# A change to a kernel

A Trainium2 kernel in Tile. Each change is traced through the code before it is run; then its result is given, and at the end why.

## The inputs

The reference program's inputs, by name, type and shape:

~~~text
x: float32 [4096, 512]
adj: int32 [4096, 4096]
L0_gnn_WQ: float32 [512, 512]
L0_gnn_WK: float32 [512, 512]
L0_gnn_WV: float32 [512, 512]
L0_gnn_we: float32 [1, 64]
L0_gnn_be: float32 [1]
L1_gnn_W_self: float32 [512, 512]
L1_gnn_b_self: float32 [512]
L1_gnn_W_nb: float32 [512, 512]
L1_gnn_b_nb: float32 [512]
L1_gnn_W_comb: float32 [1024, 512]
L1_gnn_b_comb: float32 [512]
~~~

## The kernel

This version passes the check below. Parts that the changes do not touch are left out, as marked.

~~~python
from contextlib import ExitStack
import concourse.bass as bass
import concourse.tile as tile
from concourse import mybir
from concourse.bass import ds, ts
from concourse.masks import make_identity
from concourse._compat import with_exitstack
F32 = mybir.dt.float32
BF16 = mybir.dt.bfloat16
I32 = mybir.dt.int32
AF = mybir.ActivationFunctionType
ALU = mybir.AluOpType
AX = mybir.AxisListType
PSUM = bass.MemoryType.PSUM
DRAM = bass.MemoryType.DRAM
P = 128
D = 512
NC = D // P
H = 8
HD = D // H
EPS = 1e-5
NEG = -1.0e30
FLOOR = -1.0e29
TIE = -(2.0**-25)
def layernorm(nc, pool, x, xn, n):
    st = pool.tile([P, n, 6], F32, tag="ln_st", name="ln_st")
    mv = pool.tile([P, n, 2], F32, tag="ln_mv", name="ln_mv")
# ... lines 28 to 30 left out
    v = pool.tile([P, n], F32, tag="ln_v", name="ln_v")
    nc.vector.tensor_scalar(v, mv[:, :, 1], EPS, None, ALU.add)
    s = pool.tile([P, n], F32, tag="ln_s", name="ln_s")
    nc.scalar.activation(s, v, AF.Sqrt)
    r = pool.tile([P, n], F32, tag="ln_r", name="ln_r")
    nc.vector.reciprocal(r, s)
    c = pool.tile([P, n], F32, tag="ln_c", name="ln_c")
# ... lines 38 to 45 left out
def split3(nc, pool, src, d1, d2, d3, shape):
    nc.scalar.copy(d1, src)
    r = pool.tile(shape, F32, tag="split_r", name="split_r")
    nc.vector.tensor_tensor(r, src, d1, ALU.subtract)
    nc.scalar.copy(d2, r)
    nc.vector.tensor_tensor(d3, r, d2, ALU.subtract)
# ... lines 52 to 69 left out
):
    nc = tc.nc
    N = x.shape[0]
    KT = N // P
    TB = 4
    NB = KT // TB
    CH = 512
    NCH = N // CH
    HALF = N // 2
    G8 = 8
    NG = KT // G8
    GPH = NG // 2
    QCH = 1024
    dram = ctx.enter_context(tc.tile_pool(name="dram", bufs=1, space=DRAM))
    qT_d = dram.tile([2, KT, P, 2, P], F32, tag="qT_d", name="qT_d")
    kT_d = dram.tile([2, P, N], F32, tag="kT_d", name="kT_d")
    vS_d = dram.tile([P, KT, 4, 3, HD], BF16, tag="vS_d", name="vS_d")
    mT_d = dram.tile([KT, P, KT, P], BF16, tag="mT_d", name="mT_d")
    x1_d = dram.tile([N, D], F32, tag="x1_d", name="x1_d")
    cpool = ctx.enter_context(tc.tile_pool(name="const", bufs=1))
    ident = cpool.tile([P, P], F32, tag="ident", name="ident")
    make_identity(nc, ident)
    identb = cpool.tile([P, P], BF16, tag="identb", name="identb")
    nc.vector.tensor_copy(identb, ident)
    deg = cpool.tile([P, KT, N // QCH], F32, tag="deg", name="deg")
    with ExitStack() as l0:
        rpool = l0.enter_context(tc.tile_pool(name="resident", bufs=1))
        kT = rpool.tile([P, 2, N], F32, tag="kT", name="kT")
        vS = rpool.tile([P, KT, 4, 3, HD], BF16, tag="vS", name="vS")
        e_all = rpool.tile([P, KT, H], F32, tag="e_all", name="e_all")
        with ExitStack() as pa:
            wp = pa.enter_context(tc.tile_pool(name="w", bufs=1))
            ap = pa.enter_context(tc.tile_pool(name="a", bufs=2))
            pst = pa.enter_context(tc.tile_pool(name="pst", bufs=2, space=PSUM))
            psm = pa.enter_context(tc.tile_pool(name="psm", bufs=4, space=PSUM))
            pse = pa.enter_context(tc.tile_pool(name="pse", bufs=1, space=PSUM))
            def load_x(b):
                xt = ap.tile([P, TB, D], F32, tag="xt", name="xt")
                nc.sync.dma_start(
                    xt, x[ds(b * TB * P, TB * P), :].rearrange("(t p) f -> p t f", p=P)
                )
                return xt
            nxt = load_x(0)
            ws = []
            for name, w in (("wq", wqT), ("wk", wkT), ("wv", wvT)):
                t = wp.tile([P, NC, D], F32, tag=name, name=name)
# ... lines 116 to 118 left out
            web = wp.tile([P, 2], F32, tag="web", name="web")
# ... lines 120 to 124 left out
            beb = wp.tile([P, 1], F32, tag="beb", name="beb")
            nc.gpsimd.dma_start(beb, be.rearrange("(o d) -> o d", o=1).to_broadcast([P, 1]))
            for b in range(NB):
# ... lines 128 to 130 left out
                xn = ap.tile([P, TB, D], F32, tag="xn", name="xn")
                layernorm(nc, ap, xt, xn, TB)
                hT = ap.tile([P, NC, TB * P], F32, tag="hT", name="hT")
                for t in range(TB):
                    pt = pst.tile([P, NC, P], F32, tag="pt", name="pt")
# ... lines 136 to 138 left out
                qst = ap.tile([P, NC, TB * P], F32, tag="qst", name="qst")
                kst = ap.tile([P, 2, TB * P], F32, tag="kst", name="kst")
                for w_s, isq in ((wq_s, True), (wk_s, False)):
                    for e in range(NC):
                        pm = psm.tile([P, TB * P], F32, tag="pm", name="pm")
# ... lines 144 to 165 left out
                vst = ap.tile([P, TB, 4, 3, HD], BF16, tag="vst", name="vst")
                for t in range(TB):
                    pm = psm.tile([P, H, HD], F32, tag="pm", name="pv")
# ... lines 169 to 183 left out
                    pe = pse.tile([P, H], F32, tag="pe", name="pe")
# ... lines 185 to 196 left out
        with ExitStack() as pb:
            bp = pb.enter_context(tc.tile_pool(name="b", bufs=2))
            b3 = pb.enter_context(tc.tile_pool(name="b3", bufs=3))
            ps_s = pb.enter_context(tc.tile_pool(name="ps_s", bufs=2, space=PSUM))
            ps_t = pb.enter_context(tc.tile_pool(name="ps_t", bufs=2, space=PSUM))
            ps_a = pb.enter_context(tc.tile_pool(name="ps_a", bufs=2, space=PSUM))
            def load_tile(g, qt):
                qT = bp.tile([P, 2, P], F32, tag="qT", name="qT")
                nc.sync.dma_start(qT, qT_d[g, qt])
                xg = bp.tile([P, 2 * P], F32, tag="xg", name="xg")
                nc.sync.dma_start(xg, x[ts(qt, P), ts(g, 2 * P)])
                am = bp.tile([P, N], BF16, tag="am", name="am")
                for j in range(N // QCH):
                    at = b3.tile([P, QCH], I32, tag="adj", name="adj")
# ... lines 211 to 215 left out
            def mask_out(qt, am):
                for j in range(N // QCH):
                    mk = bp.tile([P, QCH], BF16, tag="mk", name="mk")
# ... lines 219 to 222 left out
                    pt = ps_t.tile([P, G8, P], BF16, tag="pt", name="ptm")
                    for i in range(G8):
                        nc.tensor.transpose(pt[:, i, :], mk[:, ts(i, P)], identb)
                    mT = bp.tile([P, G8, P], BF16, tag="mT", name="mT")
                    nc.scalar.copy(mT, pt)
                    nc.gpsimd.dma_start(mT_d[qt, :, ts(j, G8), :], mT)
            def compare(u, s, hf):
                S, m = u["S"][s], u["m"][s]
                hd = b3.tile([P, HALF], BF16, tag="hd", name="hd")
                nc.vector.tensor_scalar(
                    hd, S[:, ts(hf, HALF)], m[:, 1:2], TIE, ALU.subtract, ALU.is_ge
                )
                u["hd"][s, hf] = hd
            def scores(u, j):
                g, qt, pr = u["at"]
                for s in range(2):
                    pss = ps_s.tile([P, CH], F32, tag=f"ps{s}", name=f"ps{s}")
# ... lines 240 to 269 left out
            def transposed(u, k):
                s, gi = divmod(k, NG)
                hd = u["hd"][s, gi // GPH]
                pt = ps_t.tile([P, G8, P], BF16, tag="pt", name="pt")
                for i in range(G8):
                    nc.tensor.transpose(
                        pt[:, i, :], hd[:, ts((gi % GPH) * G8 + i, P)], identb
                    )
                hT = b3.tile([P, G8, P], BF16, tag="hdT", name="hdT")
                if k % 2 == 0:
                    nc.scalar.copy(hT, pt)
                else:
                    nc.vector.tensor_copy(hT, pt)
                return hT
            def values(u, k, hT):
                g, qt, pr = u["at"]
                s, gi = divmod(k, NG)
                if gi == 0:
                    u["av"] = ps_a.tile([P, 3 * HD], F32, tag="av", name="av")
# ... lines 289 to 297 left out
                if gi == NG - 1:
# ... lines 299 to 304 left out
                    if pr == 1 and s == 1:
                        xo = bp.tile([P, 2 * P], F32, tag="xo", name="xo")
# ... lines 307 to 313 left out
            NK = 2 * NG
            for ti in range(len(tiles) + 1):
                for pr in range(2):
                    u = None
                    if ti < len(tiles):
                        g, qt = tiles[ti]
                        if pr == 0:
                            qT, xg, am = loaded
                            o = bp.tile([P, 2 * P], F32, tag="o", name="o")
                        if g == 1 and qt == 0:
                            nc.sync.dma_start(kT[:, pr, :], kT_d[pr])
                        u = {
                            "at": (g, qt, pr), "qT": qT, "xg": xg, "am": am, "o": o,
                            "S": [b3.tile([P, N], F32, tag="S", name="S") for _ in range(2)],
                            "m": [b3.tile([P, 2], F32, tag=f"m{s}", name=f"m{s}") for s in range(2)],
# ... lines 329 to 333 left out
                    for j in range(max(NCH, NK)):
                        if u is not None and j < NCH:
                            scores(u, j)
                        if prev is not None and j < NK:
                            if j == GPH - 1:
                                compare(prev, 1, 0)
# ... lines 340 to 344 left out
                            hT = h1
                        if u is not None and j == NCH // 2 - 1:
                            rowmax(u, 0)
                    if prev is not None:
                        values(prev, NK - 1, hT)
                        pg, pqt, ppr = prev["at"]
                        if (pg, pqt) == (0, KT - 1):
                            nc.sync.dma_start(
                                vS[:, :, 2 * ppr : 2 * ppr + 2], vS_d[:, :, 2 * ppr : 2 * ppr + 2]
                            )
                    if u is not None:
                        rowmax(u, 1)
                        compare(u, 0, 0)
                        compare(u, 0, 1)
                        if pr == 0:
                            if g == 0:
                                mask_out(qt, am)
                        if pr == 0 and ti + 1 < len(tiles):
                            loaded = load_tile(*tiles[ti + 1])
                    prev = u
    with ExitStack() as l1:
        rp = l1.enter_context(tc.tile_pool(name="l1res", bufs=1))
        rdeg = rp.tile([P, KT], F32, tag="rdeg", name="rdeg")
# ... lines 368 to 370 left out
        Gs = rp.tile([P, KT, 3, D], BF16, tag="Gs", name="Gs")
        R = rp.tile([P, KT, D], F32, tag="R", name="R")
        with ExitStack() as pf:
            fp = pf.enter_context(tc.tile_pool(name="fold", bufs=1))
            pst = pf.enter_context(tc.tile_pool(name="pst1", bufs=2, space=PSUM))
            psm = pf.enter_context(tc.tile_pool(name="psm1", bufs=4, space=PSUM))
            wS = fp.tile([P, NC, D], F32, tag="wS", name="wS")
            wN = fp.tile([P, NC, D], F32, tag="wN", name="wN")
            bb = fp.tile([P, D], F32, tag="bb", name="bb")
            nc.sync.dma_start(bb, bcomb.rearrange("(o d) -> o d", o=1).to_broadcast([P, D]))
            with tc.tile_pool(name="foldtmp", bufs=1) as ft:
                for k, (wT, bias, dst) in enumerate(((wselfT, bself, wS), (wnbT, bnb, wN))):
                    wt = ft.tile([P, NC, D], F32, tag="wt", name="wt")
                    nc.sync.dma_start(wt, wT.rearrange("(c p) f -> p c f", p=P))
                    wc = ft.tile([P, NC, D], F32, tag="wc", name="wc")
                    nc.sync.dma_start(wc, wcomb[ts(k, D), :].rearrange("(c p) f -> p c f", p=P))
                    bc = ft.tile([P, NC], F32, tag="bc", name="bc")
                    nc.sync.dma_start(bc, bias.rearrange("(c p) -> p c", p=P))
                    bw = ft.tile([P, NC, P], F32, tag="bw", name="bw")
                    for c in range(NC):
                        nc.vector.tensor_copy(bw[:, c, :], bc[:, c : c + 1].to_broadcast([P, P]))
                    for i in range(NC):
                        pm = psm.tile([P, D], F32, tag="pm", name="pmw")
                        for c in range(NC):
# ... lines 395 to 397 left out
                            )
                        nc.scalar.copy(dst[:, i, :], pm)
                    pm = psm.tile([P, D], F32, tag="pm", name="pmb")
                    for c in range(NC):
# ... lines 402 to 405 left out
            fq = pf.enter_context(tc.tile_pool(name="f2", bufs=2))
            for qt in range(KT):
                xt = fq.tile([P, 1, D], F32, tag="xt", name="xt1")
                nc.sync.dma_start(xt[:, 0, :], x1_d[ts(qt, P), :])
                xn = fq.tile([P, 1, D], F32, tag="xn", name="xn1")
                layernorm(nc, fq, xt, xn, 1)
                pt = pst.tile([P, NC, P], F32, tag="pt", name="pt1")
                for c in range(NC):
                    nc.tensor.transpose(pt[:, c, :], xn[:, 0, ts(c, P)], ident)
                hT = fq.tile([P, NC, P], F32, tag="hT", name="hT1")
                nc.scalar.activation(hT, pt, AF.Relu)
                pg = psm.tile([P, D], F32, tag="pm", name="pg")
                pr_ = psm.tile([P, D], F32, tag="pm", name="pr")
                for dst, w in ((pg, wN), (pr_, wS)):
                    for c in range(NC):
                        nc.tensor.matmul(
                            dst, hT[:, c, :], w[:, c, :], start=(c == 0), stop=(c == NC - 1)
                        )
                split3(nc, fq, pg, Gs[:, qt, 0, :], Gs[:, qt, 1, :], Gs[:, qt, 2, :], [P, D])
                nc.vector.tensor_tensor(R[:, qt, :], pr_, bb, ALU.add)
        with ExitStack() as pc:
            cp = pc.enter_context(tc.tile_pool(name="c", bufs=3))
            psc = pc.enter_context(tc.tile_pool(name="psc", bufs=2, space=PSUM))
            for qt in range(KT):
                mT = cp.tile([P, KT, P], BF16, tag="mT1", name="mT1")
                nc.sync.dma_start(mT, mT_d[qt])
                x1 = cp.tile([P, D], F32, tag="x1", name="x1")
                nc.sync.dma_start(x1, x1_d[ts(qt, P), :])
                pa_ = psc.tile([P, D], F32, tag="agg", name="agg")
                for kt in range(KT):
                    for t in range(3):
                        nc.tensor.matmul(
                            pa_, mT[:, kt, :], Gs[:, kt, t, :],
                            start=(kt == 0 and t == 0), stop=(kt == KT - 1 and t == 2),
                        )
                y = cp.tile([P, D], F32, tag="y", name="y")
                nc.vector.scalar_tensor_tensor(
                    y, pa_, rdeg[:, qt : qt + 1], R[:, qt, :], ALU.mult, ALU.add
                )
                nc.vector.scalar_tensor_tensor(y, y, 0.0, x1, ALU.max, ALU.add)
                nc.gpsimd.dma_start(out[ts(qt, P), :], y)
SEG = 256
NPL = 4096 // SEG
LIST = 24
LEV = 4
BINS = 32
META = 64
M_PEN = LIST
M_DEG = 2 * LIST
M_LN = M_DEG + 1
M_RD = M_LN + 2
ROW = D + META
M_X = ROW
ROWX = ROW + D
CAPS = (24, 15, 14, 13, 12, 12, 12, 11, 11, 11, 10, 10, 10, 10, 9, 9,
        9, 9, 9, 8, 8, 8, 8, 8, 7, 7, 7, 7, 6, 6, 6, 5)
GRP = 4
GMAX = 6
DENSE = 8
MAGIC = 0x5F3759DF
def stats_of(nc, pool, x, mv):
    st = pool.tile([P, 6], F32, tag="st_s", name="st_s")
    nc.vector.bn_stats(st, x)
    nc.vector.bn_aggr(mv, st)
def newton(nc, pool, v, r, n, steps):
    c = pool.tile([P, n], F32, tag="nw_c", name="nw_c")
    for _ in range(steps):
        nc.vector.tensor_tensor(c, r, r, ALU.mult)
        nc.vector.tensor_tensor(c, c, v, ALU.mult)
        nc.vector.tensor_scalar(c, c, -0.5, 1.5, ALU.mult, ALU.add)
        nc.vector.tensor_tensor(r, r, c, ALU.mult)
# ... lines 477 to 479 left out
):
    nc = tc.nc
    N = x.shape[0]
    KT = N // P
    TB = 2
    NB = KT // TB
    dram = ctx.enter_context(tc.tile_pool(name="sdram", bufs=1, space=DRAM))
    K_d = dram.tile([N + P, ROWX], F32, tag="K_d", name="K_d")
    V_d = dram.tile([N * H, HD], F32, tag="V_d", name="V_d")
    G_d = dram.tile([N + P, D], F32, tag="G_d", name="G_d")
    W_d = dram.tile([N, SEG], F32, tag="W_d", name="W_d")
    X1_d = dram.tile([N, D], F32, tag="X1_d", name="X1_d")
    cp = ctx.enter_context(tc.tile_pool(name="sconst", bufs=1))
    ident = cp.tile([P, P], F32, tag="sid", name="sid")
    make_identity(nc, ident)
    identb = cp.tile([P, P], BF16, tag="sidb", name="sidb")
    nc.vector.tensor_copy(identb, ident)
    beb = cp.tile([P, 1], F32, tag="sbe", name="sbe")
    nc.gpsimd.dma_start(beb, be.rearrange("(o d) -> o d", o=1).to_broadcast([P, 1]))
    hio = cp.tile([P, H], F32, tag="hio", name="hio")
    nc.gpsimd.iota(hio, [[1, H]], base=0, channel_multiplier=0, allow_small_or_imprecise_dtypes=True)
    ones = cp.tile([P, P], F32, tag="s1", name="s1")
    nc.vector.memset(ones, 1.0)
    flags = cp.tile([P, KT], F32, tag="flags", name="flags")
    nc.vector.memset(flags, 0.0)
    nfl = [0]
    def flag_col():
        nfl[0] += 1
        return flags[:, nfl[0] - 1 : nfl[0]]
    perm = cp.tile([P, KT], I32, tag="perm", name="perm")
    sidx = cp.tile([P, KT, LIST], I32, tag="sidx", name="sidx")
    smeta = cp.tile([P, KT, 8], F32, tag="smeta", name="smeta")
    cnts = cp.tile([P, KT], F32, tag="cnts", name="cnts")
    wN = cp.tile([P, NC, D], F32, tag="swN", name="swN")
    bb = cp.tile([P, D], F32, tag="sbb", name="sbb")
    wp = ctx.enter_context(tc.tile_pool(name="sw", bufs=1))
    hT = wp.tile([P, KT, NC, P], F32, tag="hT_R", name="hTall")
    ws = {}
    def load_w(name, w, tag):
        t = wp.tile([P, NC, D], F32, tag=tag, name=name)
        nc.sync.dma_start(t, w.rearrange("(c p) f -> p c f", p=P))
        ws[name] = t
    V_w = V_d.rearrange("(n h) d -> n (h d)", h=H)
    def project(dst, h, w):
        for c in range(NC):
            nc.tensor.matmul(dst, h[:, c, :], w[:, c, :], start=(c == 0), stop=(c == NC - 1))
    def values(t, ps, pool, eng):
        pv = ps.tile([P, D], F32, tag="pm", name="pv")
        project(pv, hT[:, t], ws["wv"])
        vs = pool.tile([P, D], F32, tag="gs", name="vs")
        nc.scalar.activation(vs, pv, AF.Copy, scale=1.0 / H)
        eng.dma_start(V_w[ts(t, P), :], vs)
    EARLY_V = 22
    with ExitStack() as pa:
        lp = pa.enter_context(tc.tile_pool(name="sl", bufs=1))
        li = pa.enter_context(ExitStack())
        ap = li.enter_context(tc.tile_pool(name="sa", bufs=2))
        a3 = li.enter_context(tc.tile_pool(name="sa3", bufs=3))
        pst = pa.enter_context(tc.tile_pool(name="spst", bufs=2, space=PSUM))
        psm = pa.enter_context(tc.tile_pool(name="spsm", bufs=3, space=PSUM))
        psw = pa.enter_context(tc.tile_pool(name="spsw", bufs=2, space=PSUM))
        XB = 4
        def load_x(b):
            xt = ap.tile([P, XB, D], F32, tag="xt", name="xt")
            nc.sync.dma_start(
                xt, x[ds(b * XB * P, XB * P), :].rearrange("(t p) f -> p t f", p=P)
            )
            return xt
        def load_adj(t):
            halves = []
            for j in range(2):
                at = a3.tile([P, N // 2], I32, tag="adjt", name="adjt")
                nc.sync.dma_start(at, adj[ts(t, P), ts(j, N // 2)])
                halves.append(at)
            j, c = divmod(t * P, N // 2)
            blk = halves[j][:, c : c + P]
# ... lines 556 to 558 left out
            )
            return halves
        nxt = load_x(0)
        load_w("wk", wkT, "w_a")
        zero = lp.tile([P, D], F32, tag="s0", name="s0")
        nc.vector.memset(zero, 0.0)
        for c in range(0, ROWX, D):
            w = min(D, ROWX - c)
            nc.gpsimd.dma_start(K_d[N : N + P, c : c + w], zero[:, 0:w])
        nc.gpsimd.dma_start(G_d[N : N + P, :], zero)
        web = lp.tile([P, H, HD], F32, tag="swe", name="swe")
        for h in range(H):
            nc.gpsimd.dma_start(web[:, h, :], we.to_broadcast([P, HD]))
        planes = lp.tile([P, NPL, P], BF16, tag="planes", name="planes")
        for s in range(NPL):
            nc.gpsimd.tensor_scalar(planes[:, s, :], ident, float(2 ** (s + 8)), None, ALU.mult)
        jrow = lp.tile([P, SEG], BF16, tag="jrow", name="jrow")
        nc.gpsimd.iota(jrow, [[1, SEG]], base=0, channel_multiplier=0, allow_small_or_imprecise_dtypes=True)
        tri = lp.tile([P, P], BF16, tag="tri", name="tri")
# ... lines 578 to 582 left out
        onesb = lp.tile([P, P], BF16, tag="onesb", name="onesb")
        nc.vector.memset(onesb, 1.0)
        binv = lp.tile([P, BINS, KT], F32, tag="binv", name="binv")
# ... lines 586 to 589 left out
        pio = lp.tile([P, P], F32, tag="pio", name="pio")
        nc.gpsimd.iota(pio, [[1, P]], base=0, channel_multiplier=0, allow_small_or_imprecise_dtypes=True)
        pcol = lp.tile([P, 1], F32, tag="pcol", name="pcol")
        nc.gpsimd.iota(pcol, [[0, 1]], base=0, channel_multiplier=1, allow_small_or_imprecise_dtypes=True)
        sgb = lp.tile([P, 1], F32, tag="sgb", name="sgb")
        nc.vector.memset(sgb, -200.0)
        dg = lp.tile([P, KT], I32, tag="dg", name="dg")
        nc.gpsimd.dma_start(
            dg, bass.AP(tensor=adj.tensor, offset=adj.offset, ap=[[N + 1, P], [P * (N + 1), KT]])
        )
        selfs = lp.tile([P, KT], F32, tag="selfs", name="selfs")
        nc.gpsimd.tensor_scalar(selfs, dg, 0.0, None, ALU.is_gt)
        slot0 = lp.tile([P, KT], F32, tag="slot0", name="slot0")
# ... lines 603 to 607 left out
        top = lp.tile([P, KT, LIST], F32, tag="top", name="top")
        meta = lp.tile([P, KT, META], F32, tag="meta", name="meta")
        nc.gpsimd.memset(meta, 0.0)
        deg = meta[:, :, M_DEG]
        def words(t, at):
            pw = psw.tile([P, SEG], F32, tag="pw", name="pw")
            nc.tensor.matmul(pw, identb, jrow, start=True, stop=False)
            for j in range(2):
                mk = ap.tile([P, N // 2], BF16, tag="mkt", name="mkt")
# ... lines 617 to 619 left out
                for i in range(NPL // 2):
# ... lines 621 to 624 left out
                    )
            return pw
        def top24(dst, src, w1, w2):
            nc.vector.max(dst[:, 0:8], src)
            nc.vector.match_replace(w1, dst[:, 0:8], src, 0.0)
            nc.vector.max(dst[:, 8:16], w1)
            nc.vector.match_replace(w2, dst[:, 8:16], w1, 0.0)
            nc.vector.max(dst[:, 16:24], w2)
        def words_top(t, pw):
            ww = ap.tile([P, SEG], F32, tag="ww", name="ww")
            nc.scalar.copy(ww, pw)
            nc.gpsimd.dma_start(W_d[ts(t, P), :], ww)
            w1 = ap.tile([P, SEG], F32, tag="w1", name="w1")
            w2 = ap.tile([P, SEG], F32, tag="w2", name="w2")
            top24(top[:, t, :], pw, w1, w2)
        BATCHES = (0, 10, 20, 28, KT)
        NBM = 10
        def decode(t0, n):
            W = n * LIST
            src = top[:, t0 : t0 + n, :].rearrange("p t l -> p (t l)")
            nc.vector.tensor_reduce(flag_col(), top[:, t0 : t0 + n, LIST - 1], AX.X, ALU.max)
            wi = lp.tile([P, NBM * LIST], I32, tag="d_wi", name="d_wi")[:, :W]
            nc.vector.tensor_copy(wi, src)
            ji = lp.tile([P, NBM * LIST], I32, tag="d_ji", name="d_ji")[:, :W]
            nc.vector.tensor_scalar(ji, wi, SEG - 1, None, ALU.bitwise_and)
            jf = lp.tile([P, NBM * LIST], F32, tag="d_jf", name="d_jf")[:, :W]
            nc.vector.tensor_scalar(jf, ji, float(1 - 127 * SEG), None, ALU.add)
            nc.vector.tensor_scalar(wi, wi, 8, None, ALU.logical_shift_right)
            wf = lp.tile([P, NBM * LIST], F32, tag="d_wf", name="d_wf")[:, :W]
            nc.vector.tensor_copy(wf, wi)
            cand = lp.tile([P, NBM, LEV, LIST], F32, tag="d_cand", name="d_cand")[:, :n]
            eb = lp.tile([P, NBM * LIST], I32, tag="d_eb", name="d_eb")[:, :W]
            pb = lp.tile([P, NBM * LIST], I32, tag="d_pb", name="d_pb")[:, :W]
# ... lines 658 to 670 left out
            lf = lp.tile([P, NBM, LIST], F32, tag="d_lf", name="d_lf")[:, :n]
            w1 = lp.tile([P, LEV * LIST], F32, tag="d_w1", name="d_w1")
            w2 = lp.tile([P, LEV * LIST], F32, tag="d_w2", name="d_w2")
# ... lines 674 to 680 left out
            z = lp.tile([P, NBM, LIST], F32, tag="d_z", name="d_z")[:, :n]
# ... lines 682 to 702 left out
        for t in range(KT):
            b, i = divmod(t, XB)
            if i == 0:
# ... lines 706 to 708 left out
                mv = ap.tile([P, XB, 2], F32, tag="mv", name="mv")
                for k in range(XB):
                    stats_of(nc, ap, xt[:, k, :], mv[:, k, :])
                v = ap.tile([P, XB], F32, tag="rs_v", name="rs_v")
                nc.vector.tensor_scalar(v, mv[:, :, 1], EPS, None, ALU.add)
                g = ap.tile([P, XB], I32, tag="rs_h", name="rs_h")
                nc.vector.tensor_scalar(g, v.bitcast(I32), 1, None, ALU.logical_shift_right)
                rs = ap.tile([P, XB], F32, tag="rs_r", name="rs_r")
# ... lines 717 to 725 left out
            hn = ap.tile([P, D], F32, tag="hn", name="hn")
# ... lines 727 to 730 left out
            pw = words(t, at)
            if pend is not None:
                words_top(*pend)
                if pend[0] + 1 in BATCHES:
# ... lines 735 to 737 left out
            pt = pst.tile([P, NC, P], F32, tag="pt", name="pt")
            for c in range(NC):
                nc.tensor.transpose(pt[:, c, :], hn[:, ts(c, P)], ident)
            nc.scalar.copy(hT[:, t], pt)
            pk = psm.tile([P, D], F32, tag="pm", name="pk")
            project(pk, hT[:, t], ws["wk"])
            ks = ap.tile([P, D], F32, tag="ks", name="ks")
# ... lines 745 to 758 left out
        fo = pa.enter_context(tc.tile_pool(name="sfo", bufs=2))
        late_v = list(range(EARLY_V, KT))
        def more_values(n):
            for t in late_v[:n]:
                values(t, psm, fo, nc.gpsimd)
            del late_v[:n]
        more_values(4)
        rk = pa.enter_context(tc.tile_pool(name="srk", bufs=1))
        degc = rk.tile([P, KT], F32, tag="degc", name="degc")
        nc.vector.tensor_scalar(degc, deg, float(BINS - 1), None, ALU.min)
        oh = rk.tile([P, BINS, KT], BF16, tag="r_oh", name="r_oh")
# ... lines 770 to 772 left out
        tot = rk.tile([P, BINS * KT], F32, tag="r_tot", name="r_tot")
        acc = rk.tile([P, BINS * KT], F32, tag="r_acc", name="r_acc")
        ohf = oh.rearrange("p b t -> p (b t)")
        HF = BINS * KT // 2
        for k in range(2):
            p_t = psm.tile([P, HF], F32, tag="pm", name="r_pt")
            nc.tensor.matmul(p_t, onesb, ohf[:, ts(k, HF)], start=True, stop=True)
            nc.scalar.copy(tot[:, ts(k, HF)], p_t)
        more_values(2)
        one = binv.rearrange("p b t -> p (b t)")
# ... lines 783 to 785 left out
        for k in range(2):
            p_p = psm.tile([P, HF], F32, tag="pm", name="r_pp")
# ... lines 788 to 794 left out
        rank = rk.tile([P, KT], I32, tag="rank", name="rank")
        nc.vector.tensor_copy(rank, degc)
        ri = rk.tile([P, 2, KT], I32, tag="r_i", name="r_i")
        nc.vector.tensor_scalar(ri[:, 0, :], rank, P - 1, None, ALU.bitwise_and)
        nc.vector.tensor_scalar(ri[:, 1, :], rank, 7, None, ALU.logical_shift_right)
        rf = rk.tile([P, 2, KT], F32, tag="r_f", name="r_f")
        nc.vector.tensor_copy(rf, ri)
        ohr = rk.tile([P, KT, KT], F32, tag="r_ohr", name="r_ohr")
# ... lines 803 to 806 left out
        tk = rk.tile([P, KT, 2, KT], BF16, tag="r_tk", name="r_tk")
# ... lines 808 to 811 left out
        ohp = rk.tile([P, KT, P], BF16, tag="r_ohp", name="r_ohp")
# ... lines 813 to 816 left out
        pp = psm.tile([P, 2, KT], F32, tag="pm", name="r_pm")
# ... lines 818 to 821 left out
        p0 = rk.tile([P, KT], F32, tag="r_p0", name="r_p0")
        nc.vector.tensor_copy(p0, pp[:, 0, :])
        nc.vector.scalar_tensor_tensor(perm, pp[:, 1, :], float(P), p0, ALU.mult, ALU.add)
    with ExitStack() as pb:
        bp = pb.enter_context(tc.tile_pool(name="sb", bufs=2))
        xp = pb.enter_context(tc.tile_pool(name="sbx", bufs=8))
        gp = pb.enter_context(tc.tile_pool(name="sg", bufs=4))
        psq = pb.enter_context(tc.tile_pool(name="spsq", bufs=2, space=PSUM))
        pst = pb.enter_context(tc.tile_pool(name="spst2", bufs=2, space=PSUM))
        psm = pb.enter_context(tc.tile_pool(name="spsm2", bufs=4, space=PSUM))
        pb.enter_context(tc.manual_schedule())
        def gather(dst, src, idx):
            nc.gpsimd.indirect_dma_start(
                out=dst, out_offset=None, in_=src,
                in_offset=bass.IndirectOffsetOnAxis(ap=idx, axis=0),
            )
        def transposed(src):
            pt = pst.tile([P, NC, P], F32, tag="tr", name="tr")
            for c in range(NC):
                nc.tensor.transpose(pt[:, c, :], src[:, ts(c, P)], ident)
            return pt
        st = [dict() for _ in range(KT)]
        def rows(r):
            km = xp.tile([P, ROWX], F32, tag="km", name="km", bufs=8)
            gather(km, K_d[:, :], perm[:, r : r + 1])
            st[r].update(km=km, xg=km[:, M_X:ROWX])
        def lists(r):
            nc.vector.tensor_copy(sidx[:, r, :], st[r]["km"][:, D : D + LIST])
        def query_norm(r):
            s = st[r]
            nc.scalar.copy(smeta[:, r, :], s["km"][:, D + M_DEG : D + M_DEG + 8])
            s["hq"] = bp.tile([P, D], F32, tag="hn", name="hq")
            nc.scalar.activation(
                s["hq"], s["xg"], AF.Relu, bias=smeta[:, r, M_LN + 1 - M_DEG : M_LN + 2 - M_DEG],
                scale=smeta[:, r, M_LN - M_DEG : M_LN + 1 - M_DEG],
            )
        def query_turn(r):
            st[r]["hqp"] = transposed(st[r]["hq"])
        def query_copy(r):
            s = st[r]
            s["hqT"] = bp.tile([P, NC, P], F32, tag="hqT", name="hqT")
            nc.scalar.copy(s["hqT"], s["hqp"])
        def query(r):
            s = st[r]
            s["q"] = psq.tile([P, D], F32, tag="q", name="q")
            project(s["q"], s["hqT"], ws["wq"])
        def key_gathers(r):
            S = CAPS[r]
            tiles = [(st[r]["km"][:, 0:D].unsqueeze(1), 0, 1)]
            todo = []
            for g0 in range(1, S, GRP):
                g = min(GRP, S - g0)
                kg = gp.tile([P, GRP, D], F32, tag="kg", name="kg")
                for i in range(g):
                    todo.append((kg[:, i, :], K_d[:, :], sidx[:, r, g0 + i : g0 + i + 1]))
                tiles.append((kg[:, :g, :], g0, g))
            st[r]["kg"] = tiles
            return todo
        def value_gathers(r):
            s = st[r]
            s["o"] = xp.tile([P, D], F32, tag="o", name="o", bufs=2)
            return [(s["o"][:, ts(h, HD)], V_d[:, :], s["vi"][:, h : h + 1]) for h in range(H)]
        def scores(r):
            s = st[r]
            sc = bp.tile([P, LIST, H], F32, tag="sc", name="sc")
            for kk, g0, g in s["kg"]:
                pr = bp.tile([P, GRP, D], F32, tag="pr", name="pr", bufs=1)
# ... lines 889 to 891 left out
                nc.vector.tensor_reduce(
                    sc[:, g0 : g0 + g, :],
                    pr[:, :g, :].rearrange("p g (h d) -> p g h d", h=H), AX.X, ALU.add,
                )
            s["sc"] = sc
        def winners(r):
            s = st[r]
            S = CAPS[r]
            sc = s["sc"]
# ... lines 901 to 906 left out
            m = bp.tile([P, H], F32, tag="m", name="m")
# ... lines 908 to 920 left out
            win = bp.tile([P, H], F32, tag="win", name="win")
# ... lines 922 to 925 left out
            vi = xp.tile([P, H], I32, tag="vi", name="vi")
            nc.vector.tensor_tensor(vi, win, hio, ALU.add)
            s["vi"] = vi
        def layer1_stats(r):
            s = st[r]
            xo = xp.tile([P, D], F32, tag="xo", name="xo", bufs=2)
            nc.vector.tensor_tensor(xo, s["xg"], s["o"], ALU.add)
            nc.sync.dma_start(X1_d[ts(r, P), :], xo)
            mv = bp.tile([P, 2], F32, tag="mv1", name="mv1")
            stats_of(nc, bp, xo, mv)
            v = bp.tile([P, 1], F32, tag="v1", name="v1")
            nc.vector.tensor_scalar(v, mv[:, 1:2], EPS, None, ALU.add)
            rs = bp.tile([P, 1], F32, tag="rs1", name="rs1")
            nc.scalar.activation(rs, v, AF.Sqrt)
            s.update(xo=xo, mv=mv, v=v, rs=rs)
        def layer1_norm(r):
            s = st[r]
            xo, mv, v, rs = (s[k] for k in ("xo", "mv", "v", "rs"))
            nc.vector.reciprocal(rs, rs)
            newton(nc, bp, v, rs, 1, 1)
            nb = bp.tile([P, 1], F32, tag="nb1", name="nb1")
            nc.vector.scalar_tensor_tensor(nb, mv[:, 0:1], -1.0, rs, ALU.mult, ALU.mult)
            hn = bp.tile([P, D], F32, tag="hn1", name="hn1")
            nc.scalar.activation(hn, xo, AF.Relu, bias=nb, scale=rs)
            s["hn"] = hn
        def layer1_turn(r):
            st[r]["hnp"] = transposed(st[r]["hn"])
        def layer1_copy(r):
            s = st[r]
            s["hT1"] = bp.tile([P, NC, P], F32, tag="hT1", name="hT1")
            nc.scalar.copy(s["hT1"], s["hnp"])
        def layer1(r):
            s = st[r]
            for k, w in (("pg", wN), ("pr", wS)):
                s[k] = psm.tile([P, D], F32, tag="pm", name=k)
                project(s[k], s["hT1"], w)
        def layer1_move(r):
            s = st[r]
            s["gs"] = bp.tile([P, D], F32, tag="gs", name="gs")
            nc.scalar.copy(s["gs"], s["pg"])
        def layer1_out(r):
            s = st[r]
            own = bp.tile([P, D], F32, tag="own", name="own", bufs=1)
            nc.vector.scalar_tensor_tensor(
                own, s["pg"], smeta[:, r, M_RD + 1 - M_DEG : M_RD + 2 - M_DEG], bb,
                ALU.mult, ALU.add,
            )
            nc.vector.tensor_tensor(R[:, r, :], s["pr"], own, ALU.add)
        def scatter(r):
            nc.gpsimd.indirect_dma_start(
                out=G_d[:, :], out_offset=bass.IndirectOffsetOnAxis(ap=perm[:, r : r + 1], axis=0),
                in_=st[r]["gs"], in_offset=None,
            )
            st[r] = None
        nc.sync.dma_start(bb, bcomb.rearrange("(o d) -> o d", o=1).to_broadcast([P, D]))
        F = wp.tile([P, 4 * NC + 2, D], F32, tag="hT_R", name="sF")
        for k, (wT, bias) in enumerate(((wselfT, bself), (wnbT, bnb))):
# ... lines 983 to 987 left out
            bc = cp.tile([P, NC], F32, tag=f"bc{k}", name="bc")
# ... lines 989 to 993 left out
        wS = wp.tile([P, NC, D], F32, tag="w_b", name="swS")
        folded = [None, None]
        def fold(k):
            folded[k] = []
            wc = F[:, ds((2 * k + 1) * NC, NC), :]
            for i in range(NC):
                pm = psm.tile([P, D], F32, tag="pm", name="pmw")
                project(pm, F[:, ds(2 * k * NC, NC), ts(i, P)], wc)
                folded[k].append(pm)
        def fold_copy(k):
            for i, pm in enumerate(folded[k]):
                nc.scalar.copy((wS, wN)[k][:, i, :], pm)
            folded[k] = psm.tile([P, D], F32, tag="pm", name="pmb")
            project(
                folded[k], F[:, 4 * NC + k, :].rearrange("p (c q) -> p c q", q=P),
                F[:, ds((2 * k + 1) * NC, NC), :],
            )
        def fold_bias(k):
            nc.vector.tensor_tensor(bb, folded[k], bb, ALU.add)
# ... lines 1013 to 1016 left out
        def dense_words():
            wg = bp.tile([P, DENSE, SEG], F32, tag="pr", name="wg", bufs=1)
            for r in range(DENSE):
                gather(wg[:, r, :], W_d[:, :], perm[:, r : r + 1])
            return wg
        def dense_turn(wg):
            wT = wp.tile([P, 2, DENSE, P], I32, tag="w_a", name="wT")
            for a in range(0, DENSE, 2):
                pt = pst.tile([P, NC, P], F32, tag="tr", name="tr")
                for h in range(2):
                    for b in range(2):
                        nc.tensor.transpose(pt[:, 2 * h + b, :], wg[:, a + b, ts(h, P)], ident)
                nc.vector.tensor_copy(
                    wT[:, :, a : a + 2, :], pt.rearrange("p (h b) q -> p h b q", h=2)
                )
            return wT
        def on(step, r):
            if 0 <= r < KT:
                return step(r)
            return []
        for i in range(-5, KT + 8):
            if i == 5:
                R = wp.tile([P, KT, D], F32, tag="hT_R", name="sR")
            a, b = on(key_gathers, i), on(value_gathers, i - 2)
            while a or b:
                for q, n in ((a, max(1, round(len(a) / max(1, len(b))))), (b, 1)):
                    for g in q[:n]:
                        gather(*g)
                    del q[:n]
            on(rows, i + 5)
            if i == KT:
                wg = dense_words()
            on(query_copy, i + 2)
            on(layer1_copy, i - 5)
            on(layer1_move, i - 7)
            on(layer1_stats, i - 3)
            on(query_norm, i + 4)
            on(query, i + 1)
            on(layer1, i - 6)
            if i == KT + 2:
                wT = dense_turn(wg)
            for step, k in between.get(i, ()):
                step(k)
            on(scores, i)
            on(layer1_out, i - 7)
            on(scatter, i - 7)
            on(winners, i)
            on(query_turn, i + 3)
            on(layer1_turn, i - 4)
            on(layer1_norm, i - 3)
            on(lists, i + 4)
    fl = ExitStack()
    fp = fl.enter_context(tc.tile_pool(name="sfl", bufs=1))
    over = fp.tile([P, KT], F32, tag="over", name="over")
    r = 0
    while r < KT:
        e = r
        while e < KT and CAPS[e] == CAPS[r]:
            e += 1
        nc.vector.tensor_scalar(
# ... lines 1077 to 1082 left out
    with tc.tile_pool(name="spsf", bufs=1, space=PSUM) as psf:
        fm = fp.tile([P, 1], F32, tag="fm", name="fm")
        nc.vector.tensor_reduce(fm, over, AX.X, ALU.max)
        nc.vector.tensor_scalar(fm, fm, 256.0, None, ALU.is_ge)
        fps = psf.tile([1, 1], F32, tag="fp", name="fp")
        nc.tensor.matmul(fps, fm, ones[:, 0:1], start=True, stop=True)
        fi = cp.tile([1, 1], I32, tag="fi", name="fi")
        nc.vector.tensor_copy(fi, fps)
    fl.close()
    with ExitStack() as pd:
        dp = pd.enter_context(tc.tile_pool(name="sd", bufs=4))
        gp = pd.enter_context(tc.tile_pool(name="sdg", bufs=3))
        psd = pd.enter_context(tc.tile_pool(name="spsd", bufs=1, space=PSUM))
        order = pd.enter_context(ExitStack())
        order.enter_context(tc.manual_schedule())
        dacc = [psd.tile([P, D], F32, tag=f"da{r}", name="da") for r in range(DENSE)]
        masks, keys = {}, {}
        def dense_mask(s):
            mk = gp.tile([P, 2, DENSE, P], F32, tag="mk", name="mk")
            nc.vector.tensor_scalar(
                mk.rearrange("p h b q -> p (h b q)").bitcast(I32),
                wT.rearrange("p h b q -> p (h b q)"), 22 - s, 0x40000000,
                ALU.logical_shift_left, ALU.bitwise_and,
            )
            masks[s] = mk
        def dense_keys(s):
            gk = gp.tile([P, 2, D], F32, tag="gk", name="gk")
            nc.scalar.dma_start(
                gk, G_d[ds(s * SEG, SEG), :].rearrange("(h p) f -> p h f", p=P)
            )
            keys[s] = gk
        def dense_sum(s):
            todo = [(h, r) for h in range(2) for r in range(DENSE)]
            if s == NPL - 1:
                todo.sort(key=lambda hr: hr[1])
            for h, r in todo:
                nc.tensor.matmul(
                    dacc[r], masks[s][:, h, r, :], keys[s][:, h, :],
                    start=(s == 0 and h == 0), stop=(s == NPL - 1 and h == 1),
                )
        def load_x1(r):
            x1 = dp.tile([P, D], F32, tag="x1", name="x1")
            nc.sync.dma_start(x1, X1_d[ts(r, P), :])
            return x1
        def finish(r, acc, by, x1):
            y = dp.tile([P, D], F32, tag="y", name="y")
            nc.vector.scalar_tensor_tensor(y, acc, by, R[:, r, :], ALU.mult, ALU.add)
            nc.vector.scalar_tensor_tensor(y, y, 0.0, x1, ALU.max, ALU.add)
            done.append((r, y))
        def put():
            r, y = done.pop(0)
            nc.gpsimd.indirect_dma_start(
                out=out[:, :], out_offset=bass.IndirectOffsetOnAxis(ap=perm[:, r : r + 1], axis=0),
                in_=y, in_offset=None,
            )
        def halved(g, n):
            while n > 1:
                h = n // 2
                nc.vector.tensor_tensor(
                    g[:, 0:h, :], g[:, 0:h, :], g[:, n - h : n, :], ALU.add
                )
                n -= h
        half = cp.tile([P, DENSE], F32, tag="half", name="half")
        nc.vector.tensor_scalar(half, smeta[:, 0:DENSE, M_RD - M_DEG], 0.5, None, ALU.mult)
        done = []
        for s in range(NPL):
            dense_keys(s)
# ... lines 1150 to 1156 left out
        for r in range(DENSE, KT):
            n = CAPS[r] - 1
            x1 = load_x1(r)
            step = -(-n // -(-n // GMAX))
            parts = []
            for g0 in range(0, n, step):
                g = min(step, n - g0)
                gg = gp.tile([P, GMAX, D], F32, tag="gg", name="gg", bufs=4)
                for i in range(g):
                    nc.gpsimd.indirect_dma_start(
                        out=gg[:, i, :], out_offset=None, in_=G_d[:, :],
                        in_offset=bass.IndirectOffsetOnAxis(
                            ap=sidx[:, r, g0 + i + 1 : g0 + i + 2], axis=0
                        ),
                    )
                halved(gg, g)
                parts.append(gg)
            acc = parts[0][:, 0, :]
            for p in parts[1:]:
                nc.vector.tensor_tensor(acc, acc, p[:, 0, :], ALU.add)
            finish(r, acc, smeta[:, r, M_RD - M_DEG : M_RD + 1 - M_DEG], x1)
            calls += n + 1
            while s < NPL and calls >= pace * (s - 2) + 16:
                dense_mask(s)
                dense_sum(s)
                s += 1
            if len(done) > 2:
                put()
        for k in range(DENSE):
            finish(k, dacc[k], half[:, k : k + 1], load_x1(k))
            put()
        while done:
            put()
        order.close()
    return nc.values_load(fi[0:1, 0:1], min_val=0, max_val=P)
def kernel_body(tc, *args):
    left = sparse_path(tc, *args)
    with tc.If(left > 0):
        general_path(tc, *args)
def program(arrays):
    import concourse.bacc as _bacc
    nc = _bacc.Bacc("TRN2", target_bir_lowering=False, num_devices=1)
    args = [
        nc.dram_tensor(n, a.shape, mybir.dt.from_np(a.dtype), kind="ExternalInput").ap()
        for n, a in arrays.items()
    ]
    args.append(
        nc.dram_tensor("out_dram", arrays["x_dram"].shape, F32, kind="ExternalOutput").ap()
    )
    with tile.TileContext(nc) as tc:
        kernel_body(tc, *args)
    return nc
def layout(inputs):
    import numpy as np
    names = [
        ("x", False), ("adj", False), ("L0_gnn_WQ", True), ("L0_gnn_WK", True),
        ("L0_gnn_WV", True), ("L0_gnn_we", False), ("L0_gnn_be", False),
        ("L1_gnn_W_self", True), ("L1_gnn_b_self", False), ("L1_gnn_W_nb", True),
        ("L1_gnn_b_nb", False), ("L1_gnn_W_comb", False), ("L1_gnn_b_comb", False),
    ]
    return {
        f"{n}_dram": np.ascontiguousarray(np.asarray(inputs[n]).T if t else np.asarray(inputs[n]))
        for n, t in names
    }
def kernel(**inputs):
    from concourse.bass_utils import run_bass_kernel_spmd as _run
    arrays = layout(inputs)
    r = _run(program(arrays), [arrays], core_ids=[0])
    return r.results[0]["out_dram"]
~~~

## The check

Each version is built for the chip and then run in the instruction-level simulator with its race detector on. The run must end, and the outputs must be finite and agree with the reference within bounds. A version can fail by a data race, a semaphore race, a deadlock, NaN or inf, wrong values, a read of memory that it has not written, or a refusal by the build. The simulator fills memory that was never written with NaN and refuses most reads of bytes that still belong to an earlier tile. Tile gives a tile its slot at its first write; tiles of one tag take their slots in the order in which the code first writes them, while other ready work may be reordered; a deadlock over slots is found when the kernel is built. The race detector takes semaphore waits and drains, with what follows from them, as order. Queue order serves between TensorE's matmuls and transposes, except in the row-tile case below; on another engine it does not order a compute instruction's write after an earlier compute instruction's read, whatever the distance. It also counts as data races, when nothing orders them, two engines on one PSUM bank and 32-partition quadrant, reads included; two matmuls from different row tiles of one tiling mode into one bank and quadrant; and two Pool instructions in which different Q7 cores both read or both write the same 16 partitions, the cores being counted from each operand's start partition. A wait on an engine's compute instruction covers its earlier compute instructions. Most reads of SBUF or PSUM bytes last written under another tensor's name are refused, padding included.

## Change 1, to the kernel above

~~~diff
--- before.py
+++ after.py
@@ -831,10 +831,23 @@
         psm = pb.enter_context(tc.tile_pool(name="spsm2", bufs=4, space=PSUM))
         pb.enter_context(tc.manual_schedule())
         def gather(dst, src, idx):
-            nc.gpsimd.indirect_dma_start(
+            last[0] = nc.gpsimd.indirect_dma_start(
                 out=dst, out_offset=None, in_=src,
                 in_offset=bass.IndirectOffsetOnAxis(ap=idx, axis=0),
             )
+        def put_rows(dst, r, src):
+            if puts and puts[-1] is last[0]:
+                nc.gpsimd.memset(gap, 0.0)
+            new = nc.gpsimd.indirect_dma_start(
+                out=dst, out_offset=bass.IndirectOffsetOnAxis(ap=perm[:, r : r + 1], axis=0),
+                in_=src, in_offset=None,
+            )
+            for old in puts:
+                tc.declare_no_dep(new.ins, old.ins, reason="disjoint rows")
+            puts.append(new)
+            last[0] = new
+        puts, last = [], [None]
+        gap = cp.tile([P, 1], F32, tag="gap", name="gap")
         def transposed(src):
             pt = pst.tile([P, NC, P], F32, tag="tr", name="tr")
             for c in range(NC):
@@ -972,10 +985,7 @@
             )
             nc.vector.tensor_tensor(R[:, r, :], s["pr"], own, ALU.add)
         def scatter(r):
-            nc.gpsimd.indirect_dma_start(
-                out=G_d[:, :], out_offset=bass.IndirectOffsetOnAxis(ap=perm[:, r : r + 1], axis=0),
-                in_=st[r]["gs"], in_offset=None,
-            )
+            put_rows(G_d[:, :], r, st[r]["gs"])
             st[r] = None
         nc.sync.dma_start(bb, bcomb.rearrange("(o d) -> o d", o=1).to_broadcast([P, D]))
         F = wp.tile([P, 4 * NC + 2, D], F32, tag="hT_R", name="sF")
@@ -1034,36 +1044,57 @@
             if 0 <= r < KT:
                 return step(r)
             return []
-        for i in range(-5, KT + 8):
+        LAST = {
+            "value": {KT - 1: KT},
+            "stats": {KT - 1: KT + 1},
+            "turn": {KT - 3: KT, KT - 2: KT + 1, KT - 1: KT + 1},
+            "copy": {KT - 3: KT + 1, KT - 2: KT + 2, KT - 1: KT + 3},
+            "layer1": {
+                KT - 5: KT, KT - 4: KT + 1, KT - 3: KT + 2, KT - 2: KT + 2, KT - 1: KT + 3
+            },
+            "move": {
+                KT - 5: KT + 1, KT - 4: KT + 2, KT - 3: KT + 3, KT - 2: KT + 3, KT - 1: KT + 4
+            },
+        }
+        def late(step, kind, i, lag):
+            out_ = []
+            for r in range(KT):
+                if LAST[kind].get(r, r + lag) == i:
+                    out_ += step(r) or []
+            return out_
+        for i in range(-5, KT + 5):
             if i == 5:
                 R = wp.tile([P, KT, D], F32, tag="hT_R", name="sR")
-            a, b = on(key_gathers, i), on(value_gathers, i - 2)
+            if i == KT:
+                late(layer1_stats, "stats", i, 3)
+            a, b = on(key_gathers, i), late(value_gathers, "value", i, 2)
             while a or b:
                 for q, n in ((a, max(1, round(len(a) / max(1, len(b))))), (b, 1)):
                     for g in q[:n]:
                         gather(*g)
                     del q[:n]
             on(rows, i + 5)
-            if i == KT:
-                wg = dense_words()
             on(query_copy, i + 2)
-            on(layer1_copy, i - 5)
-            on(layer1_move, i - 7)
-            on(layer1_stats, i - 3)
+            late(layer1_copy, "copy", i, 5)
+            late(layer1_move, "move", i, 7)
+            if i != KT:
+                late(layer1_stats, "stats", i, 3)
             on(query_norm, i + 4)
             on(query, i + 1)
-            on(layer1, i - 6)
-            if i == KT + 2:
+            late(layer1, "layer1", i, 6)
+            if i == KT + 3:
                 wT = dense_turn(wg)
             for step, k in between.get(i, ()):
                 step(k)
             on(scores, i)
-            on(layer1_out, i - 7)
-            on(scatter, i - 7)
+            late(layer1_out, "move", i, 7)
+            late(scatter, "move", i, 7)
+            if i == KT + 1:
+                wg = dense_words()
             on(winners, i)
+            late(layer1_norm, "stats", i, 3)
             on(query_turn, i + 3)
-            on(layer1_turn, i - 4)
-            on(layer1_norm, i - 3)
+            late(layer1_turn, "turn", i, 4)
             on(lists, i + 4)
     fl = ExitStack()
     fp = fl.enter_context(tc.tile_pool(name="sfl", bufs=1))
@@ -1121,20 +1152,16 @@
                     start=(s == 0 and h == 0), stop=(s == NPL - 1 and h == 1),
                 )
         def load_x1(r):
-            x1 = dp.tile([P, D], F32, tag="x1", name="x1")
+            x1 = dp.tile([P, D], F32, tag="x1", name="x1", bufs=6)
             nc.sync.dma_start(x1, X1_d[ts(r, P), :])
             return x1
         def finish(r, acc, by, x1):
-            y = dp.tile([P, D], F32, tag="y", name="y")
+            y = dp.tile([P, D], F32, tag="y", name="y", bufs=8)
             nc.vector.scalar_tensor_tensor(y, acc, by, R[:, r, :], ALU.mult, ALU.add)
             nc.vector.scalar_tensor_tensor(y, y, 0.0, x1, ALU.max, ALU.add)
             done.append((r, y))
         def put():
-            r, y = done.pop(0)
-            nc.gpsimd.indirect_dma_start(
-                out=out[:, :], out_offset=bass.IndirectOffsetOnAxis(ap=perm[:, r : r + 1], axis=0),
-                in_=y, in_offset=None,
-            )
+            put_rows(out[:, :], *done.pop(0))
         def halved(g, n):
             while n > 1:
                 h = n // 2
@@ -1145,6 +1172,7 @@
         half = cp.tile([P, DENSE], F32, tag="half", name="half")
         nc.vector.tensor_scalar(half, smeta[:, 0:DENSE, M_RD - M_DEG], 0.5, None, ALU.mult)
         done = []
+        puts.clear()
         for s in range(NPL):
             dense_keys(s)
         ahead = 3
@@ -1163,12 +1191,7 @@
                 g = min(step, n - g0)
                 gg = gp.tile([P, GMAX, D], F32, tag="gg", name="gg", bufs=4)
                 for i in range(g):
-                    nc.gpsimd.indirect_dma_start(
-                        out=gg[:, i, :], out_offset=None, in_=G_d[:, :],
-                        in_offset=bass.IndirectOffsetOnAxis(
-                            ap=sidx[:, r, g0 + i + 1 : g0 + i + 2], axis=0
-                        ),
-                    )
+                    gather(gg[:, i, :], G_d[:, :], sidx[:, r, g0 + i + 1 : g0 + i + 2])
                 halved(gg, g)
                 parts.append(gg)
             acc = parts[0][:, 0, :]
@@ -1182,9 +1205,10 @@
                 s += 1
             if len(done) > 2:
                 put()
-        for k in range(DENSE):
-            finish(k, dacc[k], half[:, k : k + 1], load_x1(k))
-            put()
+            if r == KT - 2:
+                for k in range(DENSE):
+                    finish(k, dacc[k], half[:, k : k + 1], load_x1(k))
+                    put()
         while done:
             put()
         order.close()
~~~

### Trace

1. The hunks, in order.
 - `gather` records its instruction in `last[0]`. New `put_rows` issues the indirect scatter, with `declare_no_dep` against earlier `puts` and a Pool `memset(gap, 0.0)` when the previous recorded DMA was also a put. New tile `gap` is [128,1] F32 in `cp`.
 - `scatter` uses `put_rows` on `G_d`.
 - The step loop ends at `KT + 5` instead of `KT + 8`. `LAST` and `late` move the tail's value, stats, turn, copy, layer1 and move steps. `dense_words` goes from KT to KT+1, `dense_turn` from KT+2 to KT+3, and `layer1_norm` goes before `query_turn`. Touched, among others: tags `o`, `xo`, `hn1`, `tr` (2 banks), `hT1`, `pm` (4 banks), `gs`, `pr`, `w_a`.
 - `x1` gets 6 bufs and `y` 8. `put` uses `put_rows`, and `puts.clear()` runs before the final phase.
 - The final gathers use `gather`. The dense `finish` calls move to `r == KT - 2`.

2. `gap`: is its storage written before it is read? Nothing reads it; the memset is its only access. Repeated memsets are Pool writes to the same partitions by the same cores. `puts` and `last` are assigned before the first call of `scatter`. This closes.

3. Unordered scatters: can two write the same rows? Each uses its own column `perm[:, r : r + 1]`, and `perm` is built as a permutation of the nodes, so the rows differ. Later `G_d` readers need every scatter to be complete, not only the last. How the builder keeps its writer history after `declare_no_dep` is not visible, so a residual doubt remains.

4. Tail timetable with KT = 32.
 - Values: r=30 and r=31 at i=32.
 - Stats and norm: r=29 at 32; 30 and 31 at 33.
 - Turn: 28 and 29 at 32; 30 and 31 at 33.
 - Copy: 27 at 32; 28 and 29 at 33; 30 at 34; 31 at 35.
 - Layer1: 26 and 27 at 32; 28 at 33; 29 and 30 at 34; 31 at 35.
 - Move, out, scatter: 25 at 32; 26 and 27 at 33; 28 at 34; 29 and 30 at 35; 31 at 36.
 The loop's last i is 36, so no row is dropped.

5. Small tags.
 - `o` has 2 bufs: at i=32, r=30 and r=31 need the slot of r=29, whose reader `layer1_stats(29)` now comes before the value gathers.
 - `xo`: r=30 and r=31 at 33; r=29's normalization was at 32.
 - `hn1`: 28 and 29 are turned at 32, before 30 and 31 are written at 33.
 - `hT1`: 28 and 29 are copied at 33 after `layer1` of 26 and 27 at 32; 30 takes 28's slot at 34, after 28's `layer1` at 33.
 - `tr`: 28 and 29 are copied out at 33 before 30 and 31 are turned at 33. `dense_turn` at 35 follows the copy of 31 at 35.
 None of these needs a release that comes later on the same path.

6. `pr` and `w_a`: `wg` is gathered at 33, after the last `scores(31)` at 31. `wT` is written at 35, after the last `query(31)` at 30. Both uses are later than the previous holders.

7. `pm`: `psm` has `bufs=4`, and `layer1(r)` takes two, `pg` and `pr`. `pg` is read by `layer1_move` on ScalarE and then by `layer1_out` on VectorE (`own, s["pg"], ...`), so its slot is freed only by `layer1_out`. In one iteration the code order is move, stats, layer1, dense_turn, layer1_out.
 - i=32: row 25 holds two slots, row 26 takes two, and row 27 waits for `layer1_out(25)`, which comes later in the code but on VectorE.

8. Is a release later in the text fatal by itself? In steady state `rows(i + 5)` writes the ninth `km` of 8 slots before `layer1_stats(i - 3)` reads the one it replaces. There Pool waits on VectorE, and that VectorE step needs only `o` gathers already issued on Pool, so the wait ends. What matters is whether the engine holding the release is itself blocked by the waiting engine.
 - i=32: VectorE before `layer1_out(25)` has `layer1_stats(29)`, which waits only on earlier gathers. No cycle.
 - i=33: rows 26 and 27 hold all four slots; row 28 waits for `layer1_out(26)`. VectorE before it has stats of 30 and 31, which wait on Pool gathers. No cycle.
 - i=34: row 28 holds two, row 29 takes two, row 30 waits for `layer1_out(28)`. Nothing stands before it on VectorE in that iteration that needs TensorE. No cycle.

9. i=35 = KT+3. Rows 29 and 30 hold all four slots, since both were computed at 34 and both go out at 35.
 - `late(layer1, "layer1", i, 6)` issues `layer1(31)`: its first matmul into a new `pg` needs row 29's `pg` slot, hence `layer1_out(29)`.
 - Next in the code is `if i == KT + 3: wT = dense_turn(wg)`: TensorE transposes into `tr`, then VectorE `tensor_copy(wT[...], pt...)`.
 - Only then comes `late(layer1_out, "move", i, 7)` for 29 and 30 on VectorE.
 On TensorE the transposes stand behind the matmul of row 31. On VectorE `layer1_out(29)` stands behind the copies, and the copies need the transposes. The Trainium skill gives VectorE a strict FIFO queue, and on TensorE only LDWEIGHTS is pulled ahead, with matmuls in program order; its page on TensorE makes a transpose a matmul. So TensorE waits for VectorE, and VectorE waits for TensorE.

10. Can something break the ring? `layer1_move(29)` on ScalarE runs but does not free `pg`, because `layer1_out(29)` reads it too. The block runs under `tc.manual_schedule()`, so the written order is taken as the engines' order. The entries of `between` are left out and cannot move `layer1_out`. In the code before the change `dense_turn` stood at KT+2, with `layer1(28)` finding two free slots beside row 27, so that version had no such wait.

11. Final phase. At `r == 30`, `calls` is the sum of `CAPS[8:31]`, 193, and `s = 15` needs `calls >= 13 * pace + 16`; `pace` is left out. Any pace up to 13.6 completes all 16 sums before the dense `finish`. The old position, with 198 calls, required at most 14. `x1` and `y` grow by 2 and 4 tiles of 2 KiB per partition, 12 KiB together; the full total cannot be formed.

12. Weighing: the ring at i=35 follows from the printed order and the four `pm` slots, and the build would meet it when it places the slots. It stays open only if the manual schedule may let the transposes or `layer1_out(29)` pass blocked work. The writer history of step 3 and the pace of step 11 rank well below. The forecast is a deadlock over the `pm` slots.

Verdict before the run: it deadlocks (chance of passing: 14 in 100).

### Result

The version deadlocked.

~~~text
DeadlockException: Deadlock detected!
Tile pg_7606 (needed by I-7607, InstMatmult from kernel.py::525) is waiting for a slot of tag 'pm' of pool 'spsm2' (bufs=4); all of that tag's slots are held by pg_7574, pg_7584, pr_7579, pr_7589.
If the tiles on a line above must be live at the same time, raise bufs= for their tag or give some of them another tag.
  line 1248, in kernel: r = _run(program(arrays), [arrays], core_ids=[0])
  line 1230, in program: with tile.TileContext(nc) as tc:
~~~

## Trying a fix

Step 9 found this fault. `pg_7606` is the `pg` of `layer1(31)`; the four holders, `pg_7574`, `pr_7579`, `pg_7584` and `pr_7589`, are rows 29 and 30. The repair places `dense_turn` behind the `layer1_out` calls that free them.

~~~diff
--- before.py
+++ after.py
@@ -1083,6 +1083,4 @@
             on(query, i + 1)
             late(layer1, "layer1", i, 6)
-            if i == KT + 3:
-                wT = dense_turn(wg)
             for step, k in between.get(i, ()):
                 step(k)
@@ -1090,4 +1088,6 @@
             late(layer1_out, "move", i, 7)
             late(scatter, "move", i, 7)
+            if i == KT + 3:
+                wT = dense_turn(wg)
             if i == KT + 1:
                 wg = dense_words()
~~~

At i=35 VectorE now reaches `layer1_out(29)` without waiting for a transpose, so row 31 gets its `pm` slots and the transposes follow it. Both `tr` slots are free after the copy of row 31, and no tile grows. The remaining risks are faults the deadlock hid: the ordering of `G_d` readers after `declare_no_dep` and the left-out `pace` before the dense `finish`. They look smaller than the chance of passing. Chance of passing: 77 in 100.

The patched version passed the check.

The run confirms that, with `dense_turn` behind `layer1_out`, every slot wait ends and the check passes; the patched version was not run on a chip. The patch cures the fault. It gives up only the place of the transposes and their copies ahead of `layer1_out(29)` and `layer1_out(30)`. Hoisting those `layer1_out` calls above `layer1(31)` is another place to mend. No run tested the scatter hunks alone.

## Why change 1 failed

The deciding rule is that a slot wait ends only if the releasing step does not depend, itself or through work ahead of it on its engine, on something that the waiting engine reaches only after the wait. It rests on the written order under `tc.manual_schedule()`. Before the change, one row ran `layer1` per step, so its two slots and those of the row before it fitted in four.

On a chip. The build stops while the instructions are being ordered, so no program exists and nothing reaches a chip.

The trace in hindsight. The forecast was right, and step 9 decided it. Steps 4 and 10 hold as well, and so does step 7, except that at `KT` the stats come before the move. The recounts agree: the row timetable of step 4, 193 and 198 calls, the bounds 13.6 and 14, and 12 KiB of growth.

Step 8's waits that end fit the message: at `KT`, row 27's `pg` would follow row 26's `pr` by 5 ids, while the reported wait comes 17 after the last holder. Step 6 rested on left-out lines for the tag of `wq`, step 10 for `between`, step 11 for `pace` and the starting `calls`. The patched version keeps the scatters of step 3 and the early dense `finish` of step 11, and its pass settles those doubts for this check.

To carry over. When a change reorders a hand-ordered pipeline, for example so that two rows share a step, count the slots each row holds until its last reader. Then check whether the step that frees them stands behind work that needs something the waiting engine issues only after the wait; work that needs only its earlier instructions does no harm.
